# Embedding, gated attention and top-256 routed feed-forward over sixteen batches

A Trainium2 kernel in raw Bass, and a series of changes to it. Each change is traced through the code, then its result is given.

The kernel treats 16 batches of 512 tokens, in four tiles of 128. The Pool queue gathers table rows; the tensor engine transposes and projects them, forms gated attention in PSUM banks of `ps`, and runs a feed-forward over 256 routed tokens of the batch before. Most matmul operands are split into a high part, written by the scalar engine, and a low part, written by the vector or Pool engine. The scalar, vector and tensor engines each run a hand-ordered prologue, two peeled steps, a loop over batches 2 to 14 and a last step. Named semaphores with a fixed count per batch, tested by `after` and `item`, order the engines; `hid` is a ring of three slots.

## The inputs

The reference program's inputs, by name, type and shape:

~~~text
x: int32 [16, 512]
L0_tok_emb_0: float32 [5000, 256]
L0_tok_proj_0: float32 [256, 256]
L0_tok_emb_1: float32 [5000, 64]
L0_tok_proj_1: float32 [256, 64]
L0_tok_emb_2: float32 [15000, 16]
L0_tok_proj_2: float32 [256, 16]
L0_tok_emb_3: float32 [7000, 4]
L0_tok_proj_3: float32 [256, 4]
L0_attn_ln1_w: float32 [256]
L0_attn_ln1_b: float32 [256]
L0_attn_Wqk: float32 [64, 256]
L0_attn_bqk: float32 [64]
L0_attn_Wv: float32 [512, 256]
L0_attn_bv: float32 [512]
L0_attn_Wg: float32 [512, 256]
L0_attn_bg: float32 [512]
L0_attn_Wo: float32 [256, 512]
L0_attn_bo: float32 [256]
L0_attn_ln2_w: float32 [256]
L0_attn_ln2_b: float32 [256]
L0_attn_gamma: float32 [4, 64]
L0_attn_beta: float32 [4, 64]
L0_attn_pos_emb: float32 [65]
L0_ffn_w_router: float32 [256]
L0_ffn_W1: float32 [256, 1024]
L0_ffn_b1: float32 [1024]
L0_ffn_W2: float32 [1024, 256]
L0_ffn_b2: float32 [256]
~~~

## The kernel

This version passes the check below. Parts that the changes do not touch are left out, as marked.

~~~python
from contextlib import ExitStack
import numpy as np
import concourse.bass as bass
from concourse import mybir
ALU = mybir.AluOpType
ACT = mybir.ActivationFunctionType
AX = mybir.AxisListType
F32 = mybir.dt.float32
F32R = mybir.dt.float32r
I32 = mybir.dt.int32
P = 128
BATCHES, SEQ = 16, 512
TILES = SEQ // P
VOCAB = 32000
WIDTHS = (256, 64, 16, 4)
ROW = sum(WIDTHS)
EC = 3
D, DC = 256, 2
QK, GROUP, MAX_REL = 64, 64, 32
H, HC = 512, 4
F, FC = 1024, 8
TOP = 256
EPS = 1e-5
RING = 3
LATE = [("before", P), ("slots", TOP), ("cos", SEQ), ("sin", SEQ)]
COLUMNS = [("ident", P), ("slot_of", 2), ("head_gain", 4), ("head_bias", 4), ("ln1_w", DC), ("ln1_b", DC),
           ("b_qk", 1), ("b_g", HC), ("b_1", FC)] + LATE
def build(nc, a, out):
    ctx = ExitStack()
    with ctx:
        def sb(name, shape, dt=F32):
            return ctx.enter_context(nc.sbuf_tensor(name, shape, dt))
        def sem(name):
            return ctx.enter_context(nc.semaphore(name))
# ... lines 35 to 41 left out
        w_1 = pair("w_1", [P, DC, F])
        w_2 = pair("w_2", [P, FC, D])
        cols = {}
        n = 0
# ... lines 46 to 50 left out
        def const(name):
            c = cols[name]
            k = early.shape[1]
            return early[:, c] if c.stop <= k else late[:, c.start - k:c.stop - k]
        ident, slot_of, head_gain, head_bias, ln1_w, ln1_b, b_qk, b_g, b_1, before, slots, cos, sin = (
            const(name) for name, _ in COLUMNS)
        rel_bias = sb("rel_bias", [P, GROUP])
        table_probe = sb("table_probe", [1, 2])
        rel_row = sb("rel_row", [1, 2 * GROUP])
        pos_row = sb("pos_row", [1, MAX_REL + 1])
        bv_rows = sb("bv_rows", [P, H], F32R)
        ones = sb("ones", [P, P], F32R)
        all_rows = sb("all_rows", [P, 5, D])
        bo_all, ln2w_all, ln2b_all, b2_all, router_all = (all_rows[:, i, :] for i in range(5))
# ... lines 65 to 73 left out
        stats = [sb(f"stats{i}", [P, TILES, 6]) for i in range(3)]
        mv = [sb(f"mv{i}", [P, TILES, 2]) for i in range(3)]
        arg = [sb(f"arg{i}", [P, TILES]) for i in range(3)]
        rstd = [sb(f"rstd{i}", [P, TILES]) for i in range(3)]
# ... lines 78 to 110 left out
        ps = ctx.enter_context(nc.psum_tensor("ps", [P, 8, 512], F32))
        rel_dram = nc.dram_tensor("rel_scratch", [GROUP, 2 * GROUP], F32, kind="Internal").ap()
        PER = {}
# ... lines 114 to 150 left out
        s_wlo = sem("s_wlo")
        def after(eng, name, b, k=None):
            per = PER[name]
            k = per - 1 if k is None else k
            if isinstance(b, int) and b < 0:
                return
            eng.wait_ge(sems[name], b * per + (k + 1))
        def item(eng, name, b, k):
            per = PER[name]
            if k < 0:
                after(eng, name, b - 1, k + per)
            else:
                after(eng, name, b, k)
        def after_apart(eng, *items):
            waits = []
            for name, b, k in items:
# ... lines 167 to 170 left out
                value = b * PER[name] + (k + 1)
                waits.append((name, value if isinstance(b, int) else eng.snap(value)))
            eng.wait_ge(s_early, 16)
            for name, value in waits:
                eng.wait_ge(sems[name], value)
        def done(ins, name):
            ins.then_inc(sems[name], 1)
        def f32(ap):
            return ap.bitcast(F32)
# ... lines 180 to 185 left out
        def tok(t):
            return slice(P * t, P * t + P)
# ... lines 188 to 198 left out
        SPLIT = dict(proj=1, qk=2, v=3, g=4, o=5, w1=7, w2=9)
        N_CONST = 16 * 3
        block = ctx.enter_context(nc.Block())
        @block.sync
        def _(sp):
            sp.dma_start(ids[:, 0:BATCHES * TILES], a["ids"]).then_inc(s_ids, 16)
            sp.dma_start(raw_proj, a["w_proj"]).then_inc(s_stage["proj"], 16)
            sp.dma_start(early[:, :], a["early"]).then_inc(s_early, 16)
            sp.dma_start(pos_row[:, :], a["pos"]).then_inc(s_pos, 16)
            sp.dma_start(raw_qk, a["w_qk"]).then_inc(s_stage["qk"], 16)
            sp.dma_start(bv_raw, a["b_v"]).then_inc(s_const, 16)
            sp.dma_start(raw_v, a["w_v"]).then_inc(s_stage["v"], 16)
            sp.dma_start(raw_g, a["w_g"]).then_inc(s_stage["g"], 16)
            sp.dma_start(all_rows[:, :, :].rearrange("p a n -> p (a n)"), a["rows"].partition_broadcast(P)).then_inc(s_const, 16)
            sp.dma_start(late[:, :], a["late"]).then_inc(s_const, 16)
            sp.dma_start(raw_o, a["w_o"]).then_inc(s_stage["o"], 16)
            for c in range(DC):
                sp.dma_start(raw_1[c], a["w_w1"][:, c:c + 1, :]).then_inc(s_stage["w1"], 16)
            sp.wait_ge(s_rel_row, 3)
            sp.dma_start(rel_dram, rel_row[0:1, :].unsqueeze(1).to_broadcast([1, GROUP, 2 * GROUP])).then_inc(s_rel_dram, 16)
            sp.wait_ge(s_rel_dram, 16)
            for g in range(2):
                rows_back = bass.AP(rel_dram.tensor, GROUP - 1, [[2 * GROUP - 1, GROUP], [1, GROUP]])
                sp.dma_start(rel_bias[GROUP * g:GROUP * g + GROUP, :], rows_back).then_inc(s_rel, 16)
            sp.wait_ge(s_wlo, SPLIT["w1"])
            for i in range(2):
                sp.dma_start(raw_2[i], a["w_w2"][:, bass.ts(i, FC // 2), :]).then_inc(s_stage["w2"], 16)
            with sp.Fori(0, BATCHES) as b:
                after(sp, "res", b)
                sp.dma_start(out[bass.ds(b * SEQ, SEQ), :].rearrange("(t p) d -> p t d", p=P), ob[:, :, :]
                             ).then_inc(sems["stored"], 16)
            sp.wait_ge(sems["stored"], 16 * BATCHES)
        @block.gpsimd
        def _(pool):
            pool.memset(neg_half[:, :], -0.5).then_inc(s_pool_set, 1)
            pool.memset(table_probe[:, :], 0.0).then_inc(s_pool_set, 1)
            pool.memset(rows[:, :, :], 0.0).then_inc(s_pool_set, 1)
            pool.memset(attnT[:, :, :], 0.0).then_inc(s_pool_set, 1)
            pool.wait_ge(s_cast, 1)
            pool.wait_ge(s_pool_set, 4)
            def gather(b, between=None):
                if not (isinstance(b, int) and b == 0):
                    for t in range(TILES):
                        pool.wait_ge(gathered[t], 16 * b)
                    after(pool, "rowsT_ps", b - 1)
                done(pool.tensor_copy(ids_now[:, :], ids[:, bass.ds(b * TILES, TILES)]), "ids")
                after(pool, "ids", b)
                if between:
                    between()
                for t in range(TILES):
                    pool.indirect_dma_start(
                        rows[:, t, 0:ROW], None, a["table"],
                        bass.IndirectOffsetOnAxis(ap=ids_now[:, t:t + 1].bitcast(mybir.dt.uint32), axis=0),
                    ).then_inc(gathered[t], 16)
# ... lines 253 to 286 left out
            def step(b, first=False, last=False):
                if not first:
                    root(2, b - 1)
                if not first:
                    add_base(b - 1)
                split_v(b)
                if not first:
                    split_y(b - 1)
                add_ln2b(b)
                def roots():
                    root(0, b + 1)
                    root(1, b)
                if last:
                    root(1, b)
                else:
                    gather(b + 2, roots)
# ... lines 303 to 311 left out
        def _(sc):
            def split_hi(k, w, raw):
                if k in ("qk", "v", "g"):
                    sc.wait_ge(s_scaled, DC * (1 + ("qk", "v", "g").index(k)))
                sc.wait_ge(s_stage[k], 16)
                sc.activation(w[0][:, :, :], raw, ACT.Copy).then_inc(s_whi, 1)
            def rows_hi(b, t):
                after(sc, "rowsT_ps", b, t)
                if t < 2:
                    after(sc, "h_ps", b - 1)
                else:
                    after(sc, "h_ps", b, 0)
                done(sc.activation(rowsT[0][:, t % 2, :], ps[:, 0, 0:EC * P], ACT.Copy), "rows_hi")
            def switch_table(function):
                sc.activation(table_probe[:, 1:2], table_probe[:, 0:1], function)
            def take_h(b, p):
                after(sc, "h_ps", b, p)
                after(sc, "z", b - 1)
                after(sc, "h_plus", b - 1)
                done(sc.activation(h[:, 2 * p:2 * p + 2, :], ps[:, 1, :].rearrange("p (t n) -> p t n", t=2),
                                   ACT.Copy, scale=float(D ** 0.5)), "h")
            def make_z(b, p):
                after(sc, "shift0", b)
                for t in (2 * p, 2 * p + 1):
                    item(sc, "zT_ps", b, t - 2)
                    done(sc.activation(z[:, t % 2, :], h[:, t, :], ACT.Identity, bias=shift[0][:, t:t + 1],
                                       scale=rstd[0][:, t:t + 1]), "z")
            def make_y(b, p):
                after(sc, "shift2", b)
                after(sc, "base", b - 1)
                after(sc, "y_lo", b - 1)
                after(sc, "score", b - 1)
                for t in (2 * p, 2 * p + 1):
                    done(sc.activation(y[:, t, :], x2[:, t, :], ACT.Identity, bias=shift[2][:, t:t + 1],
                                       scale=rstd[2][:, t:t + 1]), "y")
            def zT_hi(b, p):
                after(sc, "zT_ps", b, 2 * p + 1)
                after(sc, "gate_ps", b - 1)
                done(sc.activation(
                    zT[0][:, :, D * p:D * p + D].rearrange("p c (t x) -> p t c x", x=P),
                    ps[:, p, :].rearrange("p (t c x) -> p t c x", t=2, c=DC), ACT.Copy), "zT_hi")
# ... lines 353 to 358 left out
            def scale_heads(b, p):
                for j in range(2):
                    if p == 0:
                        after(sc, "qk", b, 2 * j)
                        after(sc, "rope", b - 1)
                    else:
                        after(sc, "rope", b, 2 if j else 0)
                    done(sc.activation(scaled[:, j, :], qk_act[:, j, :], ACT.Identity,
                                       bias=head_bias[:, 2 * p + j:2 * p + j + 1],
                                       scale=head_gain[:, 2 * p + j:2 * p + j + 1]), "scaled")
            def take_v(b, ts):
                for t in ts:
                    after(sc, "v_ps", b, t)
                    after(sc, "out_ps", b - 1)
                    done(sc.activation(v[:, t, :], ps[:, 2 + t % 2, :], ACT.Silu), "v")
            def take_gate(b, e):
                after(sc, "gate_ps", b, e)
                if e < 2:
                    after(sc, "scaled", b)
                else:
                    after(sc, "base", b - 1)
                done(sc.activation(gate[:, e, :], ps[:, e % 2, :], ACT.Silu, bias=b_g[:, e:e + 1]), "gate")
# ... lines 381 to 383 left out
            def y_hi(b, p):
                after(sc, "y", b, 2 * p + 1)
                after(sc, "ys_ps", b - 1)
                done(sc.activation(y_split[0][:, 2 * p:2 * p + 2, :], y[:, 2 * p:2 * p + 2, :], ACT.Copy), "y_hi")
            def upd_hi(b):
                after(sc, "upd", b)
                done(sc.activation(updp[0][:, :, :], upd[:, :, :], ACT.Copy), "upd_hi")
            def gelu(b, f):
                after(sc, "ff1_ps", b, f // 2)
                item(sc, "hid_lo", b, f - 2)
                item(sc, "hid_hi", b, f - 2)
                done(sc.activation(act[:, f % 2, :], ps[:, 5 + 2 * (f // 2 % 2), half(f)], ACT.Gelu_apprx_tanh,
                                   bias=b_1[:, f:f + 1]), "act")
                after(sc, "act", b, f)
                item(sc, "ff2_ps", b, f - RING)
                done(sc.activation(hid[0][:, f % RING, :], act[:, f % 2, :], ACT.Copy), "hid_hi")
            def take_lk(b):
                after(sc, "lkT_ps", b)
                after(sc, "kv_ps", b - 1)
                done(sc.activation(lk[:, :, 0, :], ps[:, 3, 0:TILES * QK].rearrange("p (t c) -> p t c", c=QK),
                                   ACT.Copy), "lk_hi")
            def v_hi(b, ts):
                for t in ts:
                    after(sc, "v", b, t)
                    after(sc, "wo_ps", b - 1)
                    done(sc.activation(v_split[0][:, t, :], v[:, t, :], ACT.Copy), "v_hi")
            def gated_hi(b, e):
                after(sc, "prod", b, e)
                after(sc, "kv_ps", b)
                done(sc.activation(gated[0][:, e, :], gate[:, e, :], ACT.Copy), "gated_hi")
            def lq_hi(b):
                after(sc, "rope", b, 2)
                after(sc, "out_ps", b - 1)
                for half_ in range(2):
                    done(sc.activation(lq[0][QK * half_:QK * half_ + QK, :], heads[0:QK, 0, :], ACT.Copy), "lq_hi")
            def lq_dup(b):
                after(sc, "lq_lo", b)
                done(sc.activation(lq[1][QK:P, :], f32(lq[1][0:QK, :]), ACT.Copy), "lq_dup")
            def take_kv(b):
                after(sc, "kv_ps", b)
                after(sc, "out_ps", b - 1)
                done(sc.activation(kv[0][:, :], ps[:, 3, :], ACT.Copy), "kv_hi")
            def router_tanh(b):
                after(sc, "score", b)
                after(sc, "weight", b - 1)
                done(sc.activation(half_tanh[:, :], score[:, :], ACT.Tanh, scale=0.5), "tanh")
            sc.wait_ge(s_pool_set, 4)
            split_hi("proj", w_proj, raw_proj)
            rows_hi(0, 0)
            rows_hi(0, 1)
            take_h(0, 0)
            split_hi("qk", w_qk, raw_qk)
            rows_hi(0, 2)
            rows_hi(0, 3)
            take_h(0, 1)
            make_z(0, 0)
            make_z(0, 1)
            zT_hi(0, 0)
            zT_hi(0, 1)
            split_hi("v", w_v, raw_v)
            split_hi("g", w_g, raw_g)
            sc.wait_ge(s_const, N_CONST)
            sc.wait_ge(s_bias, 3)
            def step(b, first=False, second=False, last=False):
                more = not last
                take_qk(b)
                scale_heads(b, 0)
                if first:
                    split_hi("o", w_o, raw_o)
                take_v(b, (0, 1))
                if not first:
                    make_y(b - 1, 0)
                    make_y(b - 1, 1)
                scale_heads(b, 1)
                v_hi(b, (0, 1))
                take_v(b, (2, 3))
                if not first:
                    y_hi(b - 1, 0)
                    y_hi(b - 1, 1)
                v_hi(b, (2, 3))
                take_gate(b, 0)
                take_gate(b, 1)
                take_lk(b)
                if first:
                    sc.wait_ge(s_stage["w1"], 16 * DC)
                    for c in range(DC):
                        sc.activation(w_1[0][:, c:c + 1, :], raw_1[c], ACT.Copy).then_inc(s_whi, 1)
                lq_hi(b)
                take_gate(b, 2)
                take_gate(b, 3)
                if not first:
                    switch_table(ACT.Gelu_apprx_tanh)
                if more:
                    rows_hi(b + 1, 0)
                take_kv(b)
                lq_dup(b)
                if more:
                    rows_hi(b + 1, 1)
                if not first:
                    take_ys(b - 1)
                gated_hi(b, 0)
                if more:
                    rows_hi(b + 1, 2)
                    take_h(b + 1, 0)
# ... lines 488 to 495 left out
                if not first:
                    gelu(b - 1, 2)
                if more:
                    take_h(b + 1, 1)
                gated_hi(b, 3)
                if first:
                    sc.wait_ge(s_stage["w2"], 16 * 2)
                    for i in range(2):
                        sc.activation(w_2[0][:, bass.ts(i, FC // 2), :], raw_2[i], ACT.Copy).then_inc(s_whi, 1)
                if not first:
                    gelu(b - 1, 3)
                if more:
                    make_z(b + 1, 0)
                if not first:
                    gelu(b - 1, 4)
                    gelu(b - 1, 5)
                if more:
                    zT_hi(b + 1, 0)
                    make_z(b + 1, 1)
                if not first:
                    gelu(b - 1, 6)
                if more:
                    zT_hi(b + 1, 1)
                if not first:
                    gelu(b - 1, 7)
                if more:
                    switch_table(ACT.Silu)
                if not first:
                    upd_hi(b - 1)
            step(0, first=True)
            step(1, second=True)
            with sc.Fori(2, BATCHES - 1) as b:
                step(b)
            step(BATCHES - 1, last=True)
# ... lines 530 to 534 left out
            take_ys(BATCHES - 1)
            for f in range(FC):
                gelu(BATCHES - 1, f)
            upd_hi(BATCHES - 1)
        @block.vector
        def _(ve):
            ve.memset(ids[:, BATCHES * TILES:], VOCAB).then_inc(s_set, 1)
            ve.wait_ge(s_ids, 16)
            ve.tensor_scalar(ids[:, 0:BATCHES * TILES], ids[:, 0:BATCHES * TILES].bitcast(mybir.dt.uint32),
                             float(VOCAB), None, ALU.min).then_inc(s_cast, 1)
            ve.wait_ge(s_pos, 16)
            mid = GROUP - 1
# ... lines 547 to 556 left out
            def split_lo(k, w, raw):
                ve.wait_ge(s_whi, SPLIT[k])
                ve.tensor_tensor(w[1][:, :, :], raw, f32(w[0][:, :, :]), ALU.subtract).then_inc(s_wlo, 1)
            def split_half_lo(k, i, w, raw):
                ve.wait_ge(s_whi, SPLIT[k] - 1 + i)
                ve.tensor_tensor(w[1], raw, f32(w[0]), ALU.subtract).then_inc(s_wlo, 1)
            def scale_weight(k, raw):
                ve.wait_ge(s_raw_used, 1 + ("qk", "g", "v").index(k))
                for c in range(DC):
                    ve.tensor_scalar(raw[:, c, :], raw[:, c, :], ln1_w[:, c:c + 1], None, ALU.mult).then_inc(s_scaled, 1)
            def normal_stats(i, b, p, x):
                for t in (2 * p, 2 * p + 1):
                    done(ve.bn_stats(stats[i][:, t, :], x(t)), f"stat{i}")
                after_apart(ve, (f"stat{i}", b, 2 * p + 1))
                for t in (2 * p, 2 * p + 1):
                    done(ve.bn_aggr(mv[i][:, t, :], stats[i][:, t, :]), f"mv{i}")
            def root_arg(i, b, scale, add):
                after(ve, f"mv{i}", b)
                after(ve, f"rstd{i}", b - 1)
                if i != 1:
                    after(ve, f"shift{i}", b - 1)
                    ve.tensor_scalar(neg_mean[i][:, :], mv[i][:, :, 0], -1.0, None, ALU.mult)
                done(ve.tensor_scalar(arg[i][:, :], mv[i][:, :, 1], scale, add, ALU.mult, ALU.add), f"arg{i}")
            def rows_lo(b, t):
                after(ve, "rows_hi", b, t)
                done(ve.tensor_tensor(rowsT[1][:, t % 2, :], ps[:, 0, 0:EC * P], f32(rowsT[0][:, t % 2, :]),
                                      ALU.subtract), "rows_lo")
            def h_stats(b, p):
                after(ve, "h", b, p)
                normal_stats(0, b, p, lambda t: h[:, t, :])
                if p == 1:
                    root_arg(0, b, 1.0 + EPS, EPS * EPS)
            def zT_lo(b, p):
                after(ve, "zT_hi", b, p)
                o = zT[1][:, :, D * p:D * p + D].rearrange("p c (t x) -> p t c x", x=P)
                hi = f32(zT[0][:, :, D * p:D * p + D]).rearrange("p c (t x) -> p t c x", x=P)
                done(ve.tensor_tensor(o, ps[:, p, :].rearrange("p (t c x) -> p t c x", t=2, c=DC), hi,
                                      ALU.subtract), "zT_lo")
            def rope(b, p):
                after(ve, "scaled", b, 2 * p)
                after(ve, "quad_ps", b - 1)
                after(ve, "lkT_ps", b - 1)
                done(ve.tensor_tensor(heads[:, p, :], scaled[:, 0, :], cos, ALU.mult), "rope")
                after(ve, "scaled", b, 2 * p + 1)
                done(ve.tensor_tensor(scaled[:, 1, :], scaled[:, 1, :], sin, ALU.mult), "rope")
                after(ve, "rope", b, 3 * p + 1)
                done(ve.tensor_tensor(heads[:, p, :], heads[:, p, :], scaled[:, 1, :], ALU.add), "rope")
            def split_lq(b):
                after(ve, "lq_hi", b)
                done(ve.tensor_tensor(lq[1][0:QK, :], heads[0:QK, 0, :], f32(lq[0][0:QK, :]), ALU.subtract), "lq_lo")
            def take_rank_row(b):
                after(ve, "rrow_ps", b)
# ... lines 609 to 611 left out
            def take_ys(b):
                after(ve, "ys_ps", b)
                done(ve.tensor_copy(ys[1][:, :, :], ps[:, 7, :].rearrange("p (c n) -> p c n", c=DC)), "ys_lo")
            def split_hidden(b, fs):
                for f in fs:
                    after(ve, "hid_hi", b, f)
                    done(ve.tensor_tensor(hid[1][:, f % RING, :], act[:, f % 2, :], f32(hid[0][:, f % RING, :]),
                                          ALU.subtract), "hid_lo")
            def take_update(b):
                after(ve, "ff2_ps", b)
                done(ve.tensor_tensor(upd[:, :, :], ps[:, 6, :].rearrange("p (k n) -> p k n", k=2),
                                      b2_all.unsqueeze(1).to_broadcast([P, 2, D]), ALU.add), "upd")
            def split_update(b):
                after(ve, "upd_hi", b)
                done(ve.tensor_tensor(updp[1][:, :, :], upd[:, :, :], f32(updp[0][:, :, :]), ALU.subtract), "upd_lo")
            def result(b):
                for t in range(TILES):
                    after(ve, "put_ps", b, t // 2)
                    after(ve, "base", b, t)
                    if t == 0 and not (isinstance(b, int) and b == 0):
                        ve.wait_ge(sems["stored"], b * 16)
                    done(ve.scalar_tensor_tensor(ob[:, t, :], ps[:, 5 + 2 * (t // 2), half(t)], weight[:, t:t + 1],
                                                 base[:, t, :], ALU.mult, ALU.add), "res")
            def take_lk(b):
                after(ve, "lk_hi", b)
                done(ve.tensor_tensor(lk[:, :, 1, :], ps[:, 3, 0:TILES * QK].rearrange("p (t c) -> p t c", c=QK),
                                      f32(lk[:, :, 0, :]), ALU.subtract), "lk_lo")
            def take_quad(b):
                after(ve, "quad_ps", b)
                blocks = [slice(GROUP * g, GROUP * g + GROUP) for g in range(2)]
                for g, r in enumerate(blocks):
                    done(ve.scalar_tensor_tensor(
                        pre[r, :, :], ps[r, 2, :].rearrange("p (t x) -> p t x", x=P)[:, :, r], 1.0 / GROUP,
                        rel_bias[r, :].unsqueeze(1).to_broadcast([GROUP, TILES, GROUP]), ALU.mult, ALU.add), "pre")
                after(ve, "out_ps", b - 1)
                for g, r in enumerate(blocks):
                    after(ve, "pre", b, g)
                    done(ve.scalar_tensor_tensor(attnT[r, :, r], pre[r, :, :], 0.0, pre[r, :, :],
                                                 ALU.max, ALU.mult), "attn")
            def split_kv(b):
                after(ve, "kv_hi", b)
                done(ve.tensor_tensor(kv[1][:, :], ps[:, 3, :], f32(kv[0][:, :]), ALU.subtract), "kv_lo")
            def take_out(b, e):
                after(ve, "out_ps", b, e)
                after(ve, "gate", b, e)
                done(ve.tensor_tensor(gate[:, e, :], ps[:, 2 if e % 2 == 0 else 4, :], gate[:, e, :], ALU.mult), "prod")
                after(ve, "gated_hi", b, e)
                done(ve.tensor_tensor(gated[1][:, e, :], gate[:, e, :], f32(gated[0][:, e, :]), ALU.subtract), "gated_lo")
            def tail1(b, p):
                after(ve, "wo_ps", b, p)
                done(ve.tensor_tensor(x2[:, 2 * p:2 * p + 2, :], ps[:, 3 + p, :].rearrange("p (t n) -> p t n", t=2),
                                      bo_all.unsqueeze(1).to_broadcast([P, 2, D]), ALU.add), "x2")
                after(ve, "x2", b, p)
                normal_stats(1, b, p, lambda t: x2[:, t, :])
                if p == 1:
                    root_arg(1, b, 1.0, EPS)
            def tail2(b, p, between=None):
                after(ve, "rstd1", b)
                after(ve, "h_plus", b)
                for t in (2 * p, 2 * p + 1):
                    done(ve.scalar_tensor_tensor(x2[:, t, :], x2[:, t, :], mv[1][:, t, 0:1], ln2w_all,
                                                 ALU.subtract, ALU.mult), "t2")
                for t in (2 * p, 2 * p + 1):
                    after(ve, "t2", b, t)
                    done(ve.scalar_tensor_tensor(x2[:, t, :], x2[:, t, :], rstd[1][:, t:t + 1], h_plus[:, t, :],
                                                 ALU.mult, ALU.add), "h2")
                if between:
                    between()
                after(ve, "h2", b, 2 * p + 1)
                normal_stats(2, b, p, lambda t: x2[:, t, :])
                if p == 1:
                    root_arg(2, b, 1.0, EPS)
            def scores(b, p):
                after(ve, "tanh", b - 1)
                for t in (2 * p, 2 * p + 1):
                    after(ve, "y", b, t)
                    item(ve, "score", b, t - 2)
                    done(ve.tensor_tensor_reduce(junk[:, half(t)], y[:, t, :], router_all, 1.0, 0.0,
                                                 ALU.mult, ALU.add, score[:, t:t + 1]), "score")
            def count_higher(b, ts):
                after(ve, "srow_ps", b)
# ... lines 693 to 713 left out
            def make_weight(b):
                after(ve, "tanh", b)
                done(ve.tensor_scalar(weight[:, :], half_tanh[:, :], 0.5, 0.5, ALU.mult, ALU.add), "weight")
            ve.wait_ge(s_early, 16)
            ve.tensor_scalar(head_gain[0:QK, 2:4], head_gain[0:QK, 2:4], 1.0 / SEQ, None, ALU.mult).then_inc(s_set, 1)
            ve.tensor_scalar(head_bias[0:QK, 2:4], head_bias[0:QK, 2:4], 1.0 / SEQ, None, ALU.mult).then_inc(s_set, 1)
            split_lo("proj", w_proj, raw_proj)
            rows_lo(0, 0)
            rows_lo(0, 1)
            h_stats(0, 0)
            scale_weight("qk", raw_qk)
            ve.tensor_tensor(b_qk, b_qk, ps[:, 3, 0:1], ALU.add).then_inc(s_bias, 1)
            split_lo("qk", w_qk, raw_qk)
            rows_lo(0, 2)
            rows_lo(0, 3)
            h_stats(0, 1)
            scale_weight("v", raw_v)
            scale_weight("g", raw_g)
            zT_lo(0, 0)
            zT_lo(0, 1)
            ve.tensor_tensor(b_g, b_g, ps[:, 4, 0:HC], ALU.add).then_inc(s_bias, 1)
            ve.wait_ge(s_const, N_CONST)
            ve.tensor_tensor(bv_sum, bv_raw, ps[0:1, 5, :], ALU.add).then_inc(s_bias, 1)
            ve.wait_ge(s_bias, 3)
            ve.wait_ge(s_set, 6)
            ve.tensor_copy(bv_rows[0:1, :], bv_sum).then_inc(s_bias, 1)
            ve.wait_ge(s_bias, 4)
            ve.tensor_tensor(bv_rows[32:33, :], bv_sum, f32(bv_rows[0:1, :]), ALU.subtract).then_inc(s_bias, 1)
            split_lo("v", w_v, raw_v)
            split_lo("g", w_g, raw_g)
            ve.wait_ge(s_pool_set, 4)
            ve.wait_ge(s_rel, 16 * 2)
            def step(b, first=False, second=False, last=False):
                more = not last
                rope(b, 0)
                if first:
                    split_lo("o", w_o, raw_o)
                if not first and not second:
                    result(b - 2)
                if not first:
# ... lines 754 to 788 left out
                if not first:
                    split_hidden(b - 1, (2,))
                if more:
                    h_stats(b + 1, 1)
                take_out(b, 3)
                if first:
                    for i in range(2):
                        split_half_lo("w2", i, both(w_2, lambda x: x[:, bass.ts(i, FC // 2), :]), raw_2[i])
                if not first:
                    split_hidden(b - 1, (3, 4, 5))
                tail1(b, 0)
                if more:
                    zT_lo(b + 1, 0)
                tail1(b, 1)
                if not first:
                    split_hidden(b - 1, (6,))
                if more:
                    zT_lo(b + 1, 1)
                if not first:
                    split_hidden(b - 1, (7,))
                if not first:
                    take_update(b - 1)
                tail2(b, 0, None if first else lambda: split_update(b - 1))
                tail2(b, 1)
            step(0, first=True)
            step(1, second=True)
            with ve.Fori(2, BATCHES - 1) as b:
                step(b)
            step(BATCHES - 1, last=True)
            result(BATCHES - 2)
# ... lines 819 to 824 left out
            take_ys(BATCHES - 1)
            split_hidden(BATCHES - 1, range(FC))
            take_update(BATCHES - 1)
            split_update(BATCHES - 1)
            result(BATCHES - 1)
        @block.tensor
        def _(pe):
            def bias_products(k):
                pe.wait_ge(s_stage[k], 16)
                if k == "qk":
                    for c in range(DC):
                        m = pe.matmul(ps[:, 3, 0:1], raw_qk[:, c, :], ln1_b[:, c:c + 1], start=(c == 0), stop=(c == 1))
                if k == "g":
                    for e in range(HC):
                        for c in range(DC):
                            m = pe.matmul(ps[:, 4, e:e + 1], raw_g[:, c, tok(e)], ln1_b[:, c:c + 1],
                                          start=(c == 0), stop=(c == 1))
                if k == "v":
                    for c in range(DC):
                        m = pe.matmul(ps[0:1, 5, :], ln1_b[:, c:c + 1], raw_v[:, c, :], start=(c == 0), stop=(c == 1))
                m.then_inc(s_raw_used, 1)
            def rows_T(b, t):
                pe.wait_ge(gathered[t], (b + 1) * 16)
                if t == 0:
                    after(pe, "gate", b - 1)
                else:
                    after(pe, "rows_lo", b, t - 1)
                for c in range(EC):
                    m = pe.transpose(ps[:, 0, tok(c)], rows[:, t, tok(c)], ident)
                done(m, "rowsT_ps")
            def embed_mm(b, t):
                after(pe, "rows_lo", b, t)
                if t == 2:
                    after(pe, "h", b, 0)
                for c in range(EC):
                    m = mm3(pe, ps[:, 1, half(t)], both(rowsT, lambda x: x[:, t % 2, tok(c)]),
                            both(w_proj, lambda x: x[:, c, :]), c == 0, c == EC - 1)
                if t % 2:
                    done(m, "h_ps")
            def z_T(b, p):
                after(pe, "rows_lo", b)
                after(pe, "h", b)
                for t in (2 * p, 2 * p + 1):
                    after(pe, "z", b, t)
                    for c in range(DC):
                        m = pe.transpose(ps[:, t // 2, D * (t % 2) + P * c:D * (t % 2) + P * c + P],
                                         z[:, t % 2, tok(c)], ident)
                    done(m, "zT_ps")
# ... lines 873 to 878 left out
            def vs(b, ts):
                after(pe, "prod", b - 1)
                after(pe, "x2", b - 1, 0)
                for t in ts:
                    if t >= 2:
                        after(pe, "v", b, t - 2)
                    pe.matmul(ps[:, 2 + t % 2, :], ones[:, :], bv_rows[:, :], start=True, stop=False)
                    for c in range(DC):
                        m = mm3(pe, ps[:, 2 + t % 2, :], both(zT, lambda x: x[:, c, tok(t)]),
                                both(w_v, lambda x: x[:, c, :]), False, c == 1)
                    done(m, "v_ps")
            def gates(b, e):
                if e < 2:
                    after(pe, "qk", b)
                else:
                    after(pe, "gate", b, e - 2)
                for c in range(DC):
                    m = mm3(pe, ps[:, e % 2, :], both(w_g, lambda x: x[:, c, tok(e)]),
                            both(zT, lambda x: x[:, c, :]), c == 0, c == 1)
                done(m, "gate_ps")
# ... lines 899 to 914 left out
            def ff1(b, g):
                if g == 0:
                    after(pe, "ys_hi", b)
                    after(pe, "ys_lo", b)
                if g >= 2:
                    after(pe, "act", b, 2 * g - 3)
                for f in (2 * g, 2 * g + 1):
                    for c in range(DC):
                        m = mm3(pe, ps[:, 5 + 2 * (g % 2), half(f)], both(w_1, lambda x: x[:, c, tok(f)]),
                                both(ys, lambda x: x[:, c, :]), c == 0, c == 1)
                done(m, "ff1_ps")
            def ff2(b, f):
                after(pe, "hid_lo", b, f)
                for k in range(2):
                    for i, j in ((0, 0), (1, 0), (0, 1)):
                        m = pe.matmul(ps[:, 6, half(k)], hid[i][:, f % RING, tok(k)], w_2[j][:, f, :],
                                      start=(f == 0 and k == 0 and i + j == 0), stop=(f == FC - 1 and j == 1),
                                      skip_group_check=True)
                done(m, "ff2_ps")
            def put_back(b):
                after(pe, "upd_lo", b)
                after(pe, "put", b)
                after(pe, "act", b)
                for t in range(TILES):
                    n = 0
                    for k in range(2):
                        for part in range(2):
                            m = pe.matmul(ps[:, 5 + 2 * (t // 2), half(t)], put[:, k, tok(t)], updp[part][:, k, :],
                                          start=(n == 0), stop=(n == 3))
                            n += 1
                    if t % 2:
                        done(m, "put_ps")
# ... lines 947 to 981 left out
            def project(b, p):
                after(pe, "gated_lo", b)
                for t in (2 * p, 2 * p + 1):
                    for e in range(HC):
                        m = mm3(pe, ps[:, 3 + t // 2, half(t)], both(gated, lambda x: x[:, e, tok(t)]),
                                both(w_o, lambda x: x[:, e, :]), e == 0, e == HC - 1)
                    if t % 2:
                        done(m, "wo_ps")
            def score_row(b):
                after(pe, "score", b)
                after(pe, "x2", b)
                for t in range(TILES):
                    m = pe.transpose(ps[:, 4, tok(t)], score[:, t:t + 1].to_broadcast([P, P]), ident)
                done(m, "srow_ps")
            pe.wait_ge(s_early, 16)
            pe.wait_ge(s_pool_set, 4)
            rows_T(0, 0)
            pe.wait_ge(s_wlo, SPLIT["proj"])
            embed_mm(0, 0)
            rows_T(0, 1)
            bias_products("qk")
            embed_mm(0, 1)
            rows_T(0, 2)
            bias_products("g")
            embed_mm(0, 2)
            rows_T(0, 3)
            embed_mm(0, 3)
            bias_products("v")
            z_T(0, 0)
            z_T(0, 1)
            pe.wait_ge(s_wlo, SPLIT["qk"])
            def step(b, first=False, second=False, last=False):
                more = not last
                qk(b)
                if first:
                    pe.wait_ge(s_bias, 5)
                    pe.wait_ge(s_set, 6)
                    pe.wait_ge(s_wlo, SPLIT["g"])
                vs(b, (0, 1))
                if not first and not second:
                    put_back(b - 2)
                vs(b, (2, 3))
                gates(b, 0)
                if not first:
                    score_row(b - 1)
                gates(b, 1)
                quad(b)
                gates(b, 2)
                gates(b, 3)
                kvs(b)
                if more:
                    rows_T(b + 1, 0)
                if not first:
                    rank_row(b - 1)
                    select(b - 1)
                if more:
                    embed_mm(b + 1, 0)
                    rows_T(b + 1, 1)
                outs(b, 0)
                if more:
                    embed_mm(b + 1, 1)
                    rows_T(b + 1, 2)
# ... lines 1044 to 1046 left out
                if not first:
                    ff1(b - 1, 0)
                if more:
                    embed_mm(b + 1, 2)
                    rows_T(b + 1, 3)
                outs(b, 2)
                if not first:
                    ff1(b - 1, 1)
                if more:
                    embed_mm(b + 1, 3)
                outs(b, 3)
                if not first:
                    ff2(b - 1, 0)
                    ff2(b - 1, 1)
                    ff1(b - 1, 2)
                    ff2(b - 1, 2)
                if first:
                    pe.wait_ge(s_wlo, SPLIT["o"])
                project(b, 0)
                if more:
                    z_T(b + 1, 0)
                project(b, 1)
                if not first:
                    ff1(b - 1, 3)
                    ff2(b - 1, 3)
                if more:
                    z_T(b + 1, 1)
                if not first:
                    for f in range(4, FC):
                        ff2(b - 1, f)
            step(0, first=True)
            step(1, second=True)
            with pe.Fori(2, BATCHES - 1) as b:
                step(b)
            step(BATCHES - 1, last=True)
            put_back(BATCHES - 2)
            score_row(BATCHES - 1)
            rank_row(BATCHES - 1)
            select(BATCHES - 1)
            ff1(BATCHES - 1, 0)
            ff1(BATCHES - 1, 1)
            for g in range(FC // 2):
                ff2(BATCHES - 1, 2 * g)
                ff2(BATCHES - 1, 2 * g + 1)
                if g < 2:
                    ff1(BATCHES - 1, g + 2)
            put_back(BATCHES - 1)
def constants():
# ... lines 1095 to 1098 left out
    return {
# ... lines 1100 to 1103 left out
        "slots": np.tile(np.arange(TOP, dtype=np.float32), (P, 1)),
        "slot_of": (np.arange(P)[:, None] + P * np.arange(2)[None, :]).astype(np.float32),
    }
def kernel(**inputs):
# ... lines 1108 to 1118 left out
    def rows_of(w, chunks):
        return np.ascontiguousarray(w.reshape(chunks, P, -1).transpose(1, 0, 2))
# ... lines 1121 to 1162 left out
    aps = {k: nc.dram_tensor("in_" + k, x.shape, mybir.dt.from_np(x.dtype), kind="ExternalInput").ap()
           for k, x in arrays.items()}
    out = nc.dram_tensor("out_0", (BATCHES * SEQ, D), F32, kind="ExternalOutput").ap()
# ... lines 1166 to 1169 left out
~~~

## The check

Each version is built for the chip and then run in the instruction-level simulator with its race detector on. The run must end, and the outputs must be finite and agree with the reference within bounds. A version can fail by a data race (a PSUM bank conflict among them), a semaphore race, a deadlock, NaN or inf, wrong values, a read of memory that it has not written, or a refusal by the build. The simulator fills memory that was never written with NaN and refuses most reads of bytes that still belong to an earlier tile.

## Change 1, to the kernel above

~~~diff
--- before.py
+++ after.py
@@ -800,16 +800,15 @@
                 if more:
                     zT_lo(b + 1, 0)
                 tail1(b, 1)
-                if not first:
-                    split_hidden(b - 1, (6,))
                 if more:
                     zT_lo(b + 1, 1)
-                if not first:
-                    split_hidden(b - 1, (7,))
-                if not first:
+                tail2(b, 0)
+                if not first:
+                    split_hidden(b - 1, (6, 7))
                     take_update(b - 1)
-                tail2(b, 0, None if first else lambda: split_update(b - 1))
                 tail2(b, 1)
+                if not first:
+                    split_update(b - 1)
             step(0, first=True)
             step(1, second=True)
             with ve.Fori(2, BATCHES - 1) as b:
@@ -994,7 +993,7 @@
                     m = pe.transpose(ps[:, 4, tok(t)], score[:, t:t + 1].to_broadcast([P, P]), ident)
                 done(m, "srow_ps")
             pe.wait_ge(s_early, 16)
-            pe.wait_ge(s_pool_set, 4)
+            pe.wait_ge(s_pool_set, 3)
             rows_T(0, 0)
             pe.wait_ge(s_wlo, SPLIT["proj"])
             embed_mm(0, 0)
@@ -1006,9 +1005,9 @@
             embed_mm(0, 2)
             rows_T(0, 3)
             embed_mm(0, 3)
-            bias_products("v")
             z_T(0, 0)
             z_T(0, 1)
+            bias_products("v")
             pe.wait_ge(s_wlo, SPLIT["qk"])
             def step(b, first=False, second=False, last=False):
                 more = not last
~~~

The change makes the vector engine run `tail2(b, 0)` before the last `split_hidden` calls and `split_update` after `tail2(b, 1)`, lowers the tensor engine's `s_pool_set` wait to 3, and issues `bias_products("v")` after both `z_T` calls. Two things are to be checked: whether `z_T(0, 1)` needs nothing queued behind `scale_weight("v")`'s wait on `s_raw_used`, and whether `tail2(b, 0)` needs nothing from the work now behind it.

`scale_weight("v", raw_v)` waits for `s_raw_used` at 3, and the third count now comes from `bias_products("v")`, behind `z_T(0, 1)` on the tensor queue. `z_T(0, 1)` waits for `rows_lo`, `h` and `z` of batch 0. The vector engine issues `rows_lo(0, 3)` and `h_stats(0, 1)`, with its `root_arg`, above `scale_weight("v")`. `make_z(0, 1)` needs `shift0` and the two `zT_ps` counts of `z_T(0, 0)`, and stands above `split_hi("v")`, the first scalar line that needs `s_scaled` at 4. So `z_T(0, 1)` ends and the third count follows.

`tail2(b, 0)` waits for `rstd1`, `h_plus`, `t2` and `h2`; its `root_arg(1, ...)` is issued in `tail1(b, 1)`. Ahead of it stands `zT_lo(b + 1, 1)`, whose `zT_hi` follows `gelu(b - 1, 6)`. That gelu needs `hid_lo` of 4 and `ff2_ps` of 3, both fed by the earlier `split_hidden(b - 1, (3, 4, 5))`. Chunks 6 and 7 feed `ff2` calls issued behind `z_T(b + 1, 1)`. `split_update(b - 1)` still runs within the step, and `put_back(b - 1)`, issued after that step, waits for `upd_lo`. The lowered `s_pool_set` wait loses nothing: `rows_T(0, 0)` waits for `gathered[0]`, whose gather the Pool issues after its own wait for 4.

Verdict: it passes the check.

Result: the version passed the check.

## Change 2, on top of change 1

~~~diff
--- before.py
+++ after.py
@@ -55,7 +55,6 @@
         ident, slot_of, head_gain, head_bias, ln1_w, ln1_b, b_qk, b_g, b_1, before, slots, cos, sin = (
             const(name) for name, _ in COLUMNS)
         rel_bias = sb("rel_bias", [P, GROUP])
-        table_probe = sb("table_probe", [1, 2])
         rel_row = sb("rel_row", [1, 2 * GROUP])
         pos_row = sb("pos_row", [1, MAX_REL + 1])
         bv_rows = sb("bv_rows", [P, H], F32R)
@@ -231,11 +230,10 @@
         @block.gpsimd
         def _(pool):
             pool.memset(neg_half[:, :], -0.5).then_inc(s_pool_set, 1)
-            pool.memset(table_probe[:, :], 0.0).then_inc(s_pool_set, 1)
             pool.memset(rows[:, :, :], 0.0).then_inc(s_pool_set, 1)
             pool.memset(attnT[:, :, :], 0.0).then_inc(s_pool_set, 1)
             pool.wait_ge(s_cast, 1)
-            pool.wait_ge(s_pool_set, 4)
+            pool.wait_ge(s_pool_set, 3)
             def gather(b, between=None):
                 if not (isinstance(b, int) and b == 0):
                     for t in range(TILES):
@@ -322,8 +320,6 @@
                 else:
                     after(sc, "h_ps", b, 0)
                 done(sc.activation(rowsT[0][:, t % 2, :], ps[:, 0, 0:EC * P], ACT.Copy), "rows_hi")
-            def switch_table(function):
-                sc.activation(table_probe[:, 1:2], table_probe[:, 0:1], function)
             def take_h(b, p):
                 after(sc, "h_ps", b, p)
                 after(sc, "z", b - 1)
@@ -427,7 +423,6 @@
                 after(sc, "score", b)
                 after(sc, "weight", b - 1)
                 done(sc.activation(half_tanh[:, :], score[:, :], ACT.Tanh, scale=0.5), "tanh")
-            sc.wait_ge(s_pool_set, 4)
             split_hi("proj", w_proj, raw_proj)
             rows_hi(0, 0)
             rows_hi(0, 1)
@@ -450,16 +445,16 @@
                 scale_heads(b, 0)
                 if first:
                     split_hi("o", w_o, raw_o)
-                take_v(b, (0, 1))
                 if not first:
                     make_y(b - 1, 0)
                     make_y(b - 1, 1)
+                take_v(b, (0, 1))
                 scale_heads(b, 1)
+                if not first:
+                    y_hi(b - 1, 0)
+                    y_hi(b - 1, 1)
                 v_hi(b, (0, 1))
                 take_v(b, (2, 3))
-                if not first:
-                    y_hi(b - 1, 0)
-                    y_hi(b - 1, 1)
                 v_hi(b, (2, 3))
                 take_gate(b, 0)
                 take_gate(b, 1)
@@ -471,8 +466,6 @@
                 lq_hi(b)
                 take_gate(b, 2)
                 take_gate(b, 3)
-                if not first:
-                    switch_table(ACT.Gelu_apprx_tanh)
                 if more:
                     rows_hi(b + 1, 0)
                 take_kv(b)
@@ -512,15 +505,10 @@
                 if more:
                     zT_hi(b + 1, 0)
                     make_z(b + 1, 1)
+                    zT_hi(b + 1, 1)
                 if not first:
                     gelu(b - 1, 6)
-                if more:
-                    zT_hi(b + 1, 1)
-                if not first:
                     gelu(b - 1, 7)
-                if more:
-                    switch_table(ACT.Silu)
-                if not first:
                     upd_hi(b - 1)
             step(0, first=True)
             step(1, second=True)
@@ -665,7 +653,7 @@
                 normal_stats(1, b, p, lambda t: x2[:, t, :])
                 if p == 1:
                     root_arg(1, b, 1.0, EPS)
-            def tail2(b, p, between=None):
+            def tail2(b, p):
                 after(ve, "rstd1", b)
                 after(ve, "h_plus", b)
                 for t in (2 * p, 2 * p + 1):
@@ -675,8 +663,6 @@
                     after(ve, "t2", b, t)
                     done(ve.scalar_tensor_tensor(x2[:, t, :], x2[:, t, :], rstd[1][:, t:t + 1], h_plus[:, t, :],
                                                  ALU.mult, ALU.add), "h2")
-                if between:
-                    between()
                 after(ve, "h2", b, 2 * p + 1)
                 normal_stats(2, b, p, lambda t: x2[:, t, :])
                 if p == 1:
@@ -727,10 +713,11 @@
             rows_lo(0, 2)
             rows_lo(0, 3)
             h_stats(0, 1)
+            zT_lo(0, 0)
+            zT_lo(0, 1)
+            ve.wait_ge(s_raw_used, 3)
             scale_weight("v", raw_v)
             scale_weight("g", raw_g)
-            zT_lo(0, 0)
-            zT_lo(0, 1)
             ve.tensor_tensor(b_g, b_g, ps[:, 4, 0:HC], ALU.add).then_inc(s_bias, 1)
             ve.wait_ge(s_const, N_CONST)
             ve.tensor_tensor(bv_sum, bv_raw, ps[0:1, 5, :], ALU.add).then_inc(s_bias, 1)
@@ -741,7 +728,7 @@
             ve.tensor_tensor(bv_rows[32:33, :], bv_sum, f32(bv_rows[0:1, :]), ALU.subtract).then_inc(s_bias, 1)
             split_lo("v", w_v, raw_v)
             split_lo("g", w_g, raw_g)
-            ve.wait_ge(s_pool_set, 4)
+            ve.wait_ge(s_pool_set, 3)
             ve.wait_ge(s_rel, 16 * 2)
             def step(b, first=False, second=False, last=False):
                 more = not last
@@ -1012,17 +999,17 @@
             def step(b, first=False, second=False, last=False):
                 more = not last
                 qk(b)
+                if not first and not second:
+                    put_back(b - 2)
                 if first:
                     pe.wait_ge(s_bias, 5)
                     pe.wait_ge(s_set, 6)
                     pe.wait_ge(s_wlo, SPLIT["g"])
                 vs(b, (0, 1))
-                if not first and not second:
-                    put_back(b - 2)
                 vs(b, (2, 3))
+                if not first:
+                    score_row(b - 1)
                 gates(b, 0)
-                if not first:
-                    score_row(b - 1)
                 gates(b, 1)
                 quad(b)
                 gates(b, 2)
~~~

The change removes `table_probe` and `switch_table`, sets the remaining `s_pool_set` waits to 3, and reorders scalar, vector and tensor work around `make_y`, `y_hi`, `zT_hi`, `zT_lo`, `put_back` and `score_row`. Two things are to be checked: whether `zT_hi(b + 1, 1)` can finish with `gelu(b - 1, 6)` queued behind it, and whether `score(b - 1)` is produced without `gates(b, 0)`.

`zT_hi(b + 1, 1)` waits for `zT_ps` of tile 3 and for `gate_ps` of batch b. `gates(b, 3)` is issued before `rows_T(b + 1, 0)`. Ahead of `z_T(b + 1, 1)` on the tensor queue stand `ff1(b - 1, 3)`, which needs `act` 3, and `ff2(b - 1, 3)`, which needs `hid_lo` 3. Both trace to `gelu(b - 1, 3)`, earlier on the scalar queue. `z_T(b + 1, 1)` itself needs `z` from `make_z(b + 1, 1)`, directly ahead of the `zT_hi`. Nothing in this chain comes from `gelu(b - 1, 6)`.

`score_row(b - 1)` waits for `x2` and `score`, and `scores` waits for `y(b - 1, t)`. `make_y(b - 1, p)` now follows `scale_heads(b, 0)`; it waits for `shift2` of b - 1 and for counts of batch b - 2. `take_gate(b, 0)`, which drains `gates(b, 0)`, stands below `take_v(b, (2, 3))`, so `make_y` never waits behind it. `result(b - 2)` gets `put_ps` from `put_back(b - 2)`, now ahead of `vs`. Nothing ahead of `scores` on the vector queue needs `gates(b, 0)` or a later tensor call, and `score` is therefore produced first. In the prologue `zT_lo(0, p)` waits for `zT_hi(0, p)`, which stands above the scalar's wait for `s_scaled` at 4. Three memsets also meet every remaining `s_pool_set` wait of 3.

Verdict: it passes the check.

Result: the version passed the check.

## Change 3, on top of change 2

~~~diff
--- before.py
+++ after.py
@@ -55,6 +55,7 @@
         ident, slot_of, head_gain, head_bias, ln1_w, ln1_b, b_qk, b_g, b_1, before, slots, cos, sin = (
             const(name) for name, _ in COLUMNS)
         rel_bias = sb("rel_bias", [P, GROUP])
+        table_probe = sb("table_probe", [1, 2])
         rel_row = sb("rel_row", [1, 2 * GROUP])
         pos_row = sb("pos_row", [1, MAX_REL + 1])
         bv_rows = sb("bv_rows", [P, H], F32R)
@@ -230,6 +231,7 @@
         @block.gpsimd
         def _(pool):
             pool.memset(neg_half[:, :], -0.5).then_inc(s_pool_set, 1)
+            pool.memset(table_probe[:, :], 0.0).then_inc(s_pool_set, 1)
             pool.memset(rows[:, :, :], 0.0).then_inc(s_pool_set, 1)
             pool.memset(attnT[:, :, :], 0.0).then_inc(s_pool_set, 1)
             pool.wait_ge(s_cast, 1)
@@ -1045,7 +1047,6 @@
                     ff2(b - 1, 0)
                     ff2(b - 1, 1)
                     ff1(b - 1, 2)
-                    ff2(b - 1, 2)
                 if first:
                     pe.wait_ge(s_wlo, SPLIT["o"])
                 project(b, 0)
@@ -1053,12 +1054,12 @@
                     z_T(b + 1, 0)
                 project(b, 1)
                 if not first:
+                    ff2(b - 1, 2)
                     ff1(b - 1, 3)
-                    ff2(b - 1, 3)
                 if more:
                     z_T(b + 1, 1)
                 if not first:
-                    for f in range(4, FC):
+                    for f in range(3, FC):
                         ff2(b - 1, f)
             step(0, first=True)
             step(1, second=True)
~~~

The change restores `table_probe` and its memset, leaves the `s_pool_set` waits at 3, and issues `ff2(b - 1, 2)` after `project(b, 1)` and `ff2(b - 1, 3)` after `z_T(b + 1, 1)`. Two things are to be checked: whether `gelu(b - 1, 5)` gets its `ff2_ps` count without a circular wait, and whether a count of 3 on `s_pool_set` orders the `attnT` memset before `take_quad` writes `attnT`.

`gelu(b - 1, 5)` waits for `ff2_ps` of chunk 2. `ff2(b - 1, 2)` now follows `project(b, 0)`, `z_T(b + 1, 0)` and `project(b, 1)`. Both `project` calls wait for `gated_lo`, which `take_out(b, 3)` completes ahead of `split_hidden(b - 1, (3, 4, 5))`. `z_T(b + 1, 0)` waits for `z` from `make_z(b + 1, 0)`, ahead of `gelu(b - 1, 4)` and `gelu(b - 1, 5)` on the scalar queue. `hid_lo` 2 comes from `split_hidden(b - 1, (2,))`, earlier still. No link returns to `gelu(b - 1, 5)`, so the count arrives. `ff2(b - 1, 3)`, which `gelu(b - 1, 6)` awaits, follows `z_T(b + 1, 1)`, fed by `make_z(b + 1, 1)` ahead of that gelu.

The memsets now add 4 in the order `neg_half`, `table_probe`, `rows`, `attnT`, so a count of 3 covers only the first three. In `gather`, the copy into `ids_now` follows the `attnT` memset on the Pool queue, and the Pool waits for `ids` before it issues the gather. By the Trainium skill's "GPSIMD Engine Reference", a core starts an instruction after its share of the one before, and completion needs all eight cores; `ids` at 1 thus covers the memset. From there `gathered[0]` gates `rows_T(0, 0)`, `rowsT_ps` gates `rows_hi(0, 0)`, and the vector's `rows_lo(0, 0)` waits for `rows_hi`, long before `take_quad`.

Verdict: it passes the check.

Result: the version passed the check.

## Change 4, to the kernel above

~~~diff
--- before.py
+++ after.py
@@ -460,6 +460,8 @@
                 if not first:
                     y_hi(b - 1, 0)
                     y_hi(b - 1, 1)
+                v_hi(b, (0, 1))
+                take_v(b, (2, 3))
                 v_hi(b, (2, 3))
                 take_gate(b, 0)
                 take_gate(b, 1)
@@ -471,8 +473,6 @@
                 lq_hi(b)
                 take_gate(b, 2)
                 take_gate(b, 3)
-                if not first:
-                    switch_table(ACT.Gelu_apprx_tanh)
                 if more:
                     rows_hi(b + 1, 0)
                 take_kv(b)
~~~

The change adds calls of `v_hi(b, (0, 1))` and `take_v(b, (2, 3))` after `y_hi` in the scalar step and drops the `switch_table(ACT.Gelu_apprx_tanh)` call. Two things are to be checked: whether the `v` and `v_hi` semaphores advance by exactly their `PER` counts in each batch, and whether every `take_v` read of `ps` banks 2 and 3 precedes the tensor engine's next writes there.

In the scalar step `v_hi(b, (0, 1))` and `take_v(b, (2, 3))` now each run twice. Every tile adds one count, so a batch adds six to `v` and six to `v_hi`, where the waits reckon four. In batch 0 the first `v_hi` call writes `v_split[0][:, 0, :]` and brings `v_hi` to 1, which frees the Pool's `split_v(0)` to read that high part and form the low one. The second call writes the tile again. Its waits are `after(sc, "v", b, t)`, met since the first `take_v`, and `after(sc, "wo_ps", b - 1)`, which returns at once for batch 0. Neither counts Pool work, so the Pool's read and this write are unordered: a data race. The bytes rewritten are equal, so this write alone would alter no value on a chip.

The surplus does harm at the second place. After batch 0 `v` stands at 6, and `vs(1, (2, 3))` waits for 5 and 6, so it overwrites banks 2 and 3 without waiting for `take_v(1, (0, 1))`. That falls in batch 1; the race in batch 0 is met first.

Verdict: it fails with a data race.

Result: the version failed with a data race.

~~~text
RaceCondition: Single-core race (core 0)
WRITE(v_or_gated_hi) without proper synchronization with prior op READ(v_or_gated_hi) which is Pool instruction #22, but this WRITE is only synchronized with Pool instructions through #16.
Prior Instruction I-140 :  PL TensorTensor wait:S[s_v_hi]>=1 out=[dt.float32r@v_or_gated_lo_set:[[2048, 128], [1, 512]]] in=[dt.float32@v_set:[[2048, 128], [1, 512]], dt.float32@v_or_gated_hi_set:[[2048, 128], [1, 512]]] op=AluOpType.subtract  update:S[s_v_lo]++1
Current Instruction I-473 : ACT Activation wait:S[s_v]>=1 out=[dt.float32r@v_or_gated_hi_set:[[2048, 128], [1, 512]]] in=[dt.float32@v_set:[[2048, 128], [1, 512]], 0, 1, 0] func=ActivationFunctionType.Copy  update:S[s_v_hi]++1
~~~

## Change 5, on top of change 2

~~~diff
--- before.py
+++ after.py
@@ -1045,7 +1045,6 @@
                     ff2(b - 1, 0)
                     ff2(b - 1, 1)
                     ff1(b - 1, 2)
-                    ff2(b - 1, 2)
                 if first:
                     pe.wait_ge(s_wlo, SPLIT["o"])
                 project(b, 0)
@@ -1053,12 +1052,12 @@
                     z_T(b + 1, 0)
                 project(b, 1)
                 if not first:
+                    ff2(b - 1, 2)
                     ff1(b - 1, 3)
-                    ff2(b - 1, 3)
                 if more:
                     z_T(b + 1, 1)
                 if not first:
-                    for f in range(4, FC):
+                    for f in range(3, FC):
                         ff2(b - 1, f)
             step(0, first=True)
             step(1, second=True)
~~~

The change issues `ff2(b - 1, 2)` after `project(b, 1)`, ahead of `ff1(b - 1, 3)`, and moves `ff2(b - 1, 3)` behind `z_T(b + 1, 1)`. Two things are to be checked: whether `project(b, 1)` and `z_T(b + 1, 0)` can finish while `gelu(b - 1, 5)` waits on `ff2_ps`, and whether each `hid` slot is read by its `ff2` before `gelu` refills it.

`project(b, 1)` waits for `gated_lo` of batch b, which `take_out(b, 3)` completes on the vector queue ahead of `split_hidden(b - 1, (3, 4, 5))`. `z_T(b + 1, 0)` needs `h` from `take_h(b + 1, 1)` and `z` from `make_z(b + 1, 0)`, both ahead of `gelu(b - 1, 4)` on the scalar queue. Both therefore finish while `gelu(b - 1, 5)` waits. The tensor engine reaches `ff2(b - 1, 2)`, whose `hid_lo` 2 is issued above `h_stats(b + 1, 1)`, and the gelu goes on. `ff2(b - 1, 3)` follows `z_T(b + 1, 1)`, fed by `make_z(b + 1, 1)`, ahead of `gelu(b - 1, 6)`.

`hid` has `RING` = 3 slots, and `gelu` of chunk f waits for `ff2_ps` of f - 3 before it writes slot `f % RING`; `split_hidden` waits for that `hid_hi`. The count sits on the last of six matmuls, and the Trainium skill's "TensorE: Matmul & The Clock Gate" has matmuls complete in program order, so all six have read the slot. Between batches, `upd_hi(b - 2)` ahead of `gelu(b - 1, 0)` waits for `upd`, which `take_update` issues after all eight `ff2` counts.

Verdict: it passes the check.

Result: the version passed the check.
